# A change to a kernel

A Trainium2 kernel in raw Bass. Each change is traced through the code before it is run; then its result is given, and at the end why.

## The inputs

From the reference program:

~~~python
kernel_name = 'mk_decoder_preln_d1_seqx_r2_480bf8'
~~~

The reference program's inputs, by name, type and shape:

~~~text
x: float32 [8, 1024, 512]
ctx_1024: float32 [8, 64, 512]
mask_BxS2_ik0: int32 [8, 64]
L0_attn_t_k: float32 [512, 512]
L0_attn_t_v: float32 [512, 512]
L0_attn_t_q: float32 [512, 512]
L0_attn_W1: float32 [128, 512]
L0_attn_b1: float32 [128]
L0_attn_W2: float32 [512, 128]
L0_attn_b2: float32 [512]
L0_xattn_Wq: float32 [512, 512]
L0_xattn_bq: float32 [512]
L0_xattn_Wk: float32 [512, 512]
L0_xattn_bk: float32 [512]
L0_xattn_Wv: float32 [512, 512]
L0_xattn_bv: float32 [512]
L0_ffn_W1: float32 [2048, 512]
L0_ffn_b1: float32 [2048]
L0_ffn_W2: float32 [512, 2048]
L0_ffn_b2: float32 [512]
~~~

## The kernel

This version passes the check below. Parts that the changes do not touch are left out, as marked.

~~~python
import math
from contextlib import ExitStack
import concourse.bass as bass
from concourse import mybir
F32, F16, BF16, F8, I32 = (mybir.dt.float32, mybir.dt.float16, mybir.dt.bfloat16, mybir.dt.float8e4, mybir.dt.int32)
ALU = mybir.AluOpType
ACT = mybir.ActivationFunctionType
AX = mybir.AxisListType
P = 128
B, N, D = 8, 1024, 512
HID = 128
HEADS, W, KEYS = 16, 32, 64
FF = 4 * D
C = D // P
G2, T4 = 2, 4
GT = T4 * P
TILES = G2 * T4
FCH = FF // P
PAIRS = HEADS // 2
WSCALE = 256.0
# ... lines 21 to 29 left out
NAT = 2 * HID + 2
HALF = FF * D // P // 2
HT_AT = TILES * 2 * NAT * 2
DPT_AT = HT_AT + 4096
GP_AT = DPT_AT + 4096
S3_AT = HT_AT + 2560
HF_AT = (GP_AT + C * NAT * 4 + 63) // 64 * 64
ARENA = HF_AT + FCH // 2 * 2 * GT * 2
RINGS = {"M": 4, "O": 2, "T": 2, "S": 3}
USES = {
    "D": {}, "K": {"M": 4}, "KQ": {"M": 4}, "DT": {"M": 4}, "TQT": {"M": 4}, "W1T": {"M": 1}, "AINIT": {"M": 2},
    "W2T0": {"M": 1}, "WQT": {"M": 4}, "WKT": {"M": 4}, "WVT": {"M": 4}, "CTXT": {"M": 4}, "KCTX": {"M": 4},
    "VCTX": {"M": 4}, "FW": {}, "ABS": {}, "MEAN": {"M": 1}, "TERa": {}, "TERb": {},
    "X0": {}, "X1": {}, "KV": {},
    "L1a": {}, "L1b": {"S": 4}, "PRE": {"M": 1}, "PRG": {}, "DHp": {"M": 2}, "DHg": {},
    "S": {"M": 5}, "U1": {"M": 4}, "U2": {"M": 1}, "U3": {"M": 2}, "A3P": {"M": 1, "S": 1},
# ... lines 46 to 69 stand in the diff
class Use:
    def __init__(self, slot, before, full, done):
        self.slot, self.before, self.full, self.done = slot, before, full, done
        self.reused = not (isinstance(before, int) and before == 0)
class Phase:
    def __init__(self, order, base):
# ... lines 76 to 78 left out
        for unit in order:
# ... lines 80 to 95 left out
def build(nc, x, ctx_in, mask, t_k, t_v, t_q, w1, b1, w2, b2, wq, bq, wk, bk, wv, bv, fw1, fb1, fw2, fb2, out):
    setup = Phase(SETUP, {r: [0] * n for r, n in RINGS.items()})
    first = Phase(FIRST, setup.after(1))
    body = Phase(BODY, first.after(1))
    last = Phase(LAST, body.after(B - 1))
    with ExitStack() as stack:
        def sb(name, shape, dt):
            return stack.enter_context(nc.sbuf_tensor(name, shape, dt))
        def sem(name):
            return stack.enter_context(nc.semaphore(name))
# ... lines 106 to 113 left out
        psO = stack.enter_context(nc.psum_tensor("psO", [P, 2, 512], F32))
# ... lines 115 to 120 left out
        fw2T = sb("fw2T", [P, FCH, D], F8)
        tqT = sb("tqT", [P, 2, C, D], F16)
# ... lines 123 to 133 left out
        w2T32, w2T16 = sb("w2T32", [P, D], F32), sb("w2T16", [P, 2, D], F16)
# ... lines 135 to 138 left out
        xin = sb("xin", [P, TILES, D], F32)
        x1 = sb("x1", [P, TILES, D], F32)
        xn1 = sb("xn1", [P, 2, TILES, D], F16)
        xT1 = sb("xT1", [P, 2 * C, N], F16)
        xnX = sb("xnX", [P, 2, T4, D], F16)
        xTF = sb("xTF", [P, 2 * C, GT], F16)
        arena = sb("arena", [P, ARENA // 2], F16)
# ... lines 146 to 158 left out
        def part(buf, start, shape, dt, rows=P):
# ... lines 160 to 176 left out
        fw2f = fw2T[:, :, :].rearrange("p a d -> p (a d)").bitcast(F32)
        un, ee = part(arena, 0, [G2, GT], F32), part(arena, 4096, [G2, GT], F32)
        nat = part(arena, 0, [TILES, 2, NAT], F16)
        hT, dpT = part(arena, HT_AT, [G2, 2, GT], F16), part(arena, DPT_AT, [G2, 2, GT], F16)
        sxb, s4b = part(arena, HT_AT, [C, P], F32), part(arena, HT_AT + 2048, [P], F32)
        tb, tw = part(arena, DPT_AT, [D], F32), part(arena, DPT_AT + 2048, [D], F32)
# ... lines 183 to 189 stand in the diff
        gT0 = part(arena, 0, [GT], BF16, rows=HEADS)
        xTQ, qs = [xTQ0, xTF], [qs0, part(xnXf, 0, [2, C, GT], F16)]
        gT = [gT0, part(xTFf, 0, [GT], BF16, rows=HEADS)]
        obuf = part(arena, GP_AT + 2048, [2, 8, W], F32)
        es = part(xn1f, 0, [2, PAIRS, GT], F16)
        def at_side(places, ph, g):
            return places[0 if ph is last else g]
        hF = part(arena, HF_AT, [FCH // 2, 2, GT], F16)
# ... lines 198 to 213 left out
        full = {r: [sem(f"{r}{i}_filled") for i in range(n)] for r, n in RINGS.items() if r != "S"}
        done = {r: [sem(f"{r}{i}_emptied") for i in range(n)] for r, n in RINGS.items() if r != "S"}
        staged = sem("xhat_staged")
        hi_done = sem("hi_done")
        split = sem("split_done")
# ... lines 219 to 225 left out
        out_stored = [sem(f"out_stored{t}") for t in range(TILES)]
# ... lines 227 to 247 left out
        xa_done = sem("x_plus_b2")
        o_done = sem("attn_added")
        xf_done = sem("x_plus_fb2")
# ... lines 251 to 254 left out
        def use(ph, unit, ring, i):
            slot, nth = ph.place[unit, ring, i]
            before = ph.start(ring, slot) + nth
            if ring == "S":
                return Use(slot, before, None, split)
            return Use(slot, before, full[ring][slot], done[ring][slot])
        def held(eng, waits):
            for sm, n in waits:
                eng.wait_ge(sm, n)
            eng.sem_inc(passed, 1)
# ... lines 265 to 279 left out
        def _(sp):
            rows = "(j p) d -> p j d"
            def load_x(b, g):
                sp.dma_start(xin[:, g * T4:(g + 1) * T4, :],
                             x[b, g * GT:(g + 1) * GT, :].rearrange("(t p) d -> p t d", p=P)).then_inc(x_loaded[g], 16)
# ... lines 285 to 320 left out
            for b in range(B):
                half = (b % 2) * KEYS
                sp.dma_start(v_scr[b], vs[half:half + KEYS, b // 2, :, :]).then_inc(scr_stored, 16)
# ... lines 324 to 344 left out
            def load_ffn(ph, b, g):
                w = (fw1 if g == 0 else fw2).rearrange("(m p) d -> p m d", p=P)
                m, d = (FCH, D) if g == 0 else (C, FF)
                for half in range(2):
# ... lines 349 to 353 left out
                    sp.dma_start(ffs[half ^ g].rearrange("p (m d) -> p m d", d=d),
                                 w[:, half * m // 2:(half + 1) * m // 2, :]).then_inc(ld[f"fw{g + 1}_{half}"], 16)
            def load_group(g):
                def unit(ph, b, _):
                    if g == 0:
                        for s in range(2):
                            sp.wait_ge(done["O"][s], ph.start("O", s))
                    load_x(b, g)
                return unit
            def load_d(ph, b, g):
                u = use(ph, ("U1", 0), "M", 1)
                sp.wait_ge(u.full, u.before + 1)
                sp.dma_start(dd[:, :, :], dn_scr).then_inc(dd_loaded, 16)
            def load_dt(ph, b, g):
                if ph is not setup:
# ... lines 369 to 384 stand in the diff
        def _(pe):
            mm = nc.tensor.matmul
            def acquire(u):
                if u.reused:
                    pe.wait_ge(u.done, u.before)
            def transposed(name, src, ready, ident=None):
                def unit(ph, b, g):
                    pe.wait_ge(idents, 6)
                    pe.wait_ge(*ready)
                    for c in range(C):
                        u = use(ph, (name, 0), "M", c)
                        acquire(u)
                        for j in range(C):
                            i = nc.tensor.transpose(psM[:, u.slot, j * P:(j + 1) * P],
                                                    src[:, j, c * P:(c + 1) * P], id32[:, :])
                        i.then_inc(u.full, 1)
                return unit
            def gram(name, right, ready):
                def unit(ph, b, g):
                    pe.wait_ge(ld["tk"], 16)
                    pe.wait_ge(*ready)
                    for c in range(C):
                        u = use(ph, (name, 0), "M", c)
                        acquire(u)
                        for j in range(C):
                            i = mm(psM[:, u.slot, :], tk[:, j, c * P:(c + 1) * P], right[:, j, :],
                                   start=(j == 0), stop=(j == C - 1))
                        i.then_inc(u.full, 1)
# ... lines 413 to 490 left out
                def unit(ph, b, g):
                    for k in range(2):
                        t = first_tile + k
                        u = use(ph, (name, g), "T", k)
                        acquire(u)
                        s = use(setup if ph is first and ln == "L1b" else ph, (ln, g), "S", t)
                        pe.wait_ge(split, s.before + 1)
                        for k in range(2 * C):
                            i = nc.tensor.transpose(psT[:, u.slot, k * P:(k + 1) * P],
                                                    src(g, t, k // C)[:, (k % C) * P:(k % C + 1) * P], id16[:, :])
                        i.then_inc(u.full, 1)
                return unit
            def triple(dst, lhs, rhs, chunks, opened=False, closes=True):
                n = 0
                for c in range(chunks):
                    for l, r in PASSES:
                        n += 1
                        i = mm(dst, lhs(l, c), rhs(r, c), start=(n == 1 and not opened),
                               stop=(closes and n == 3 * chunks))
                return i
# ... lines 511 to 533 left out
            def residual_h(ph, b, g):
                for k in range(G2):
                    u = use(ph, ("DHp", 0), "M", k)
                    pe.wait_ge(h_split, 2 * b + k + 1)
                    triple(psM[:, u.slot, :], lambda l, c: G16[:, l, :], lambda r, c: hT[:, k, r, :], 1,
                           opened=True).then_inc(u.full, 1)
            def h_transposes(name, first_tile):
                def unit(ph, b, g):
                    for i in range(2):
                        t = first_tile + i
                        if t % T4 == 0:
                            pe.wait_ge(dp_split, 2 * b + t // T4 + 1)
# ... lines 546 to 552 left out
            def sums(ph, b, g):
# ... lines 554 to 582 left out
            def update(ph, b, g):
# ... lines 584 to 593 left out
                mm(psM[:, u.slot, :], s3[:, 0:HID], w2T32[:, :], start=False, stop=True).then_inc(u.full, 1)
# ... lines 595 to 599 left out
                mm(psM[:, u.slot, :], s4b, w2T32[:, :], start=False, stop=True).then_inc(u.full, 1)
                chunked(use(ph, ("U1", 0), "M", 2), kk, lambda j: s12[:, j, 0:HID], C)
                chunked(use(ph, ("U1", 0), "M", 3), kq, lambda j: s12[:, j, 0:HID], C)
            def new_w2(ph, b, g):
# ... lines 604 to 609 left out
            def new_pg(ph, b, g):
# ... lines 611 to 621 left out
                for j in range(C):
                    i = mm(psM[:, u.slot, 0:HID], new[:, j, :], new[:, j, :], start=(j == 0), stop=(j == C - 1))
                i.then_inc(u.full, 1)
            def pre2(ph, b, g):
                pe.wait_ge(u1, (b + 1) * U1_STEPS)
                u = use(ph, ("A3P", g), "M", 0)
# ... lines 628 to 650 stand in the diff
                    if first_chunk == 0:
                        in_sbuf(ph, ("T2b", g))
                    for k in range(2):
                        m = first_chunk + k
                        u = use(ph, (name, g), "M", k)
                        acquire(u)
                        triple(psM[:, u.slot, :], lambda l, c: wqT[:, l, c, m * P:(m + 1) * P],
                               lambda r, c: at_side(xTQ, ph, g)[:, r * C + c, :], C).then_inc(u.full, 1)
                return unit
            def guard(name, first_tile):
                def unit(ph, c_, g):
                    if first_tile == 0:
                        if g == 0:
                            pe.wait_ge(ctx_loaded, 160 * c_ + 160)
                        s = use(ph, ("Qb", g), "S", 1)
                        pe.wait_ge(split, s.before + 1)
# ... lines 667 to 687 left out
            def scores(name, first_pair):
                def unit(ph, c_, g):
                    u = use(ph, ("GT", g), "T", 0)
                    pe.wait_ge(u.done, u.before + 1)
                    for k in range(4):
                        q = first_pair + k
                        m, half = q // 2, slice((q % 2) * P, (q % 2 + 1) * P)
                        u = use(ph, (name, g), "M", k)
                        acquire(u)
                        triple(psM[:, u.slot, :], lambda l, c: kbd[:, l, m, half], lambda r, c: at_side(qs, ph, g)[:, r, m, :], 1,
                               closes=False)
# ... lines 699 to 701 left out
            def weighted_values(name, first_tile):
                def unit(ph, c_, g):
                    for k in range(4):
# ... lines 705 to 708 left out
                        for j in range(4):
                            q = 4 * i + j
                            if t == 0:
                                s = use(ph, ("STa" if q < 4 else "STb", g), "S", q % 4)
                                pe.wait_ge(split, s.before + 1)
# ... lines 714 to 719 left out
            def ffn1(name, first_chunk):
                def unit(ph, c_, g):
                    for k in range(4):
                        f = first_chunk + k
                        u = use(ph, (name, g), "M", k)
                        waits = [(u.done, u.before)]
                        if f == 0 and g == 0:
                            waits += [(done["T"][s], ph.start("T", s)) for s in range(2)]
                        elif f == 0:
                            for t in range(2):
                                tr = use(ph, ("T3b", g), "T", t)
                                waits.append((tr.done, tr.before + 1))
                        held(pe, waits)
                        for c in range(C):
                            for hl in range(2):
                                i = mm(psM[:, u.slot, :], fw1T[:, c, f * P:(f + 1) * P], xTF[:, hl * C + c, :],
# ... lines 736 to 759 stand in the diff
                "DT": transposed("DT", dn, (d_ready, 1)), "TQT": transposed("TQT", tq, (ld["tq"], 16)),
                "WQT": transposed("WQT", wqs, (ld["wq"], 16)), "WKT": transposed("WKT", wks, (ld["wk"], 16)),
                "WVT": transposed("WVT", wvs, (ld["wv"], 16)), "CTXT": transposed("CTXT", ctxs, (ld["ctx"], 16)),
                "W1T": w1_transposed, "AINIT": a_init, "W2T0": w2_transposed, "KCTX": keys, "VCTX": values,
                "MEAN": mean, "TTa": ternary("TTa", 0), "TTb": ternary("TTb", 1),
                "T1a": tile_transposes("L1b", "T1a", 0, lambda g, t, hl: xn1[:, hl, g * T4 + t, :]),
                "T1b": tile_transposes("L1b", "T1b", 2, lambda g, t, hl: xn1[:, hl, g * T4 + t, :]),
                "T2a": tile_transposes("L2b", "T2a", 0, lambda g, t, hl: xnX[:, hl, t, :]),
                "T2b": tile_transposes("L2b", "T2b", 2, lambda g, t, hl: xnX[:, hl, t, :]),
                "T3a": tile_transposes("L3b", "T3a", 0, lambda g, t, hl: xnX[:, hl, t, :]),
# ... lines 770 to 782 stand in the diff
            activation = nc.scalar.activation
            def copied(name, dst):
                def unit(ph, b, g):
                    if name == "CTXT":
                        act.wait_ge(ld["small"], 112)
                    if name == "K":
                        act.wait_ge(scr_stored, STORED)
                    if name == "KQ":
                        act.wait_ge(v_split, C)
                    for c in range(C):
                        u = use(ph, (name, 0), "M", c)
                        act.wait_ge(u.full, u.before + 1)
                        activation(dst[:, c, :], psM[:, u.slot, :], ACT.Copy).then_inc(u.done, 1)
                return unit
            def weight_hi(name, dst):
                def unit(ph, b, g):
                    for c in range(C):
                        u = use(ph, (name, 0), "M", c)
                        act.wait_ge(u.full, u.before + 1)
                        activation(dst[:, HI, c, :], psM[:, u.slot, :], ACT.Copy, scale=WSCALE).then_inc(wt_hi, 1)
                return unit
            def one_block(name, dst):
                def unit(ph, b, g):
                    u = use(ph, (name, 0), "M", 0)
                    act.wait_ge(u.full, u.before + 1)
                    activation(dst, psM[:, u.slot, :].rearrange("p (j h) -> p j h", j=C), ACT.Copy).then_inc(u.done, 1)
                return unit
            def magnitudes(ph, b, g):
# ... lines 811 to 815 left out
                for half in range(2):
                    act.wait_ge(ld[f"fw{g + 1}_{half}"], 16)
                    if g + half:
                        act.wait_ge(abs_done, 2 * g + half)
                    activation(tern, ffs[half ^ g], ACT.Abs, accum_out=asum[:, g, half:half + 1]).then_inc(abs_done, 1)
# ... lines 821 to 834 left out
            def stage_free(ph, unit, i):
                s = use(ph, unit, "S", i)
                if not (isinstance(s.before, int) and s.before < RINGS["S"]):
                    act.wait_ge(split, s.before - (RINGS["S"] - 1))
                return stage[:, s.slot, :]
            def normalized(k, name, src):
                def unit(ph, b, g):
                    act.wait_ge(lnp[k], LN_STEPS * (2 * b + g + 1))
                    for t in range(T4):
                        dst = stage_free(ph, (name, g), t)
                        activation(dst, src[:, g * T4 + t, :], ACT.Identity, bias=nm[:, k, g, t:t + 1],
                                   scale=rs[:, k, g, t:t + 1]).then_inc(staged, 1)
                return unit
            def collect(name, first_tile, dst):
                def unit(ph, b, g):
                    for k in range(2):
                        t = first_tile + k
                        u = use(ph, (name, g), "T", k)
                        act.wait_ge(u.full, u.before + 1)
                        activation(dst(ph, g)[:, :, t * P:(t + 1) * P],
                                   psT[:, u.slot, :].rearrange("p (a d) -> p a d", d=P), ACT.Copy).then_inc(u.done, 1)
# ... lines 856 to 866 left out
                def unit(ph, b, g):
                    for k in range(2):
                        u = use(ph, (name, 0), "T", k)
                        act.wait_ge(u.full, u.before + 1)
                        activation(nat[:, first_tile + k, :, 0:2 * HID],
                                   psT[:, u.slot, 0:4 * P].rearrange("p (a d) -> p a d", a=2), ACT.Copy).then_inc(u.done, 1)
                return unit
            def new_hidden(ph, b, g):
# ... lines 875 to 878 left out
            def queries(name, first_chunk):
                def unit(ph, c_, g):
                    for k in range(2):
                        m = first_chunk + k
                        u = use(ph, (name, g), "M", k)
                        act.wait_ge(u.full, u.before + 1)
                        dst = stage_free(ph, (name, g), k)
                        activation(dst, psM[:, u.slot, :], ACT.Identity, bias=bqc[:, m:m + 1],
                                   scale=1.0 / WSCALE).then_inc(u.done, 1)
                return unit
# ... lines 889 to 893 left out
                def unit(ph, c_, g):
                    for k in range(4):
                        u = use(ph, (name, g), "M", k)
                        act.wait_ge(u.full, u.before + 1)
                        dst = stage_free(ph, (name, g), k)
                        activation(dst, psM[:, u.slot, :], ACT.Exp, bias=mbc[:, :], scale=1.0 / SQW).then_inc(u.done, 1)
                return unit
            def ffn_hidden(name, first_chunk):
                def unit(ph, c_, g):
                    for k in range(4):
                        f = first_chunk + k
                        u = use(ph, (name, g), "M", k)
                        act.wait_ge(u.full, u.before + 1)
                        dst = stage_free(ph, (name, g), k)
                        activation(dst, psM[:, u.slot, :], ACT.Gelu, bias=fb1c[:, f:f + 1]).then_inc(u.done, 1)
# ... lines 909 to 954 left out
                def unit(ph, b, g):
                    tt, at = nc.gpsimd.tensor_tensor, LN_STEPS * (2 * b + g)
                    pool.wait_ge(stats[k], 2 * b + g + 1)
                    tt(ve[:, k, :], mv[:, k, :, 1], eps[:, :], ALU.add).then_inc(lnp[k], 1)
                    tt(nm[:, k, g, :], mv[:, k, :, 0], minus1[:, :], ALU.mult).then_inc(lnp[k], 1)
                    pool.wait_ge(lnp[k], at + 1)
                    tt(rs[:, k, g, :], ve[:, k, :], neghalf[:, :], ALU.pow).then_inc(lnp[k], 1)
                    pool.wait_ge(lnp[k], at + 3)
                    tt(nm[:, k, g, :], nm[:, k, g, :], rs[:, k, g, :], ALU.mult).then_inc(lnp[k], 1)
# ... lines 964 to 971 left out
                def unit(ph, c_, g):
                    for k in range(4):
                        u = use(ph, (name, g), "O", k)
                        pool.wait_ge(u.done, u.before + 1)
                        xt = x1[:, g * T4 + first_tile + k // 2, k % 2 * 256:(k % 2 + 1) * 256]
                        nc.gpsimd.tensor_tensor(xt, xt, obuf[:, k % 2, :, :].rearrange("p h w -> p (h w)"),
                                                ALU.add).then_inc(o_done, 1)
# ... lines 979 to 988 left out
        def _(dve):
# ... lines 990 to 1010 left out
                def unit(ph, b, g):
                    for c in range(C):
                        u = use(ph, (name, 0), "M", c)
                        weights_seen[0] += 1
                        dve.wait_ge(wt_hi, weights_seen[0])
                        v.scalar_tensor_tensor(out=dst[:, LO, c, :], in0=psM[:, u.slot, :], scalar=WSCALE,
                                               in1=dst[:, HI, c, :], op0=ALU.mult, op1=ALU.subtract).then_inc(u.done, 1)
# ... lines 1018 to 1020 left out
            def a_init(ph, b, g):
                dve.wait_ge(ld["small"], 112)
                step = 0
                for k, (f32, f16, scale) in enumerate(((A32, A16, 1.0), (Aq32, Aq16, WSCALE))):
# ... lines 1025 to 1028 left out
                    v.tensor_scalar(f16[:, HI], f32[:, :, :], scale, None, ALU.mult).then_inc(init, 1)
                    dve.wait_ge(init, step + 1)
                    v.scalar_tensor_tensor(out=f16[:, LO], in0=f32[:, :, :], scalar=scale, in1=f16[:, HI],
                                           op0=ALU.mult, op1=ALU.subtract).then_inc(init, 1)
                    step += 2
            def w2_init(ph, b, g):
# ... lines 1035 to 1038 left out
                v.tensor_scalar(w2T16[:, HI], w2T32[:, :], WSCALE, None, ALU.mult).then_inc(init, 1)
                dve.wait_ge(init, 5)
                v.scalar_tensor_tensor(out=w2T16[:, LO], in0=w2T32[:, :], scalar=WSCALE, in1=w2T16[:, HI],
                                       op0=ALU.mult, op1=ALU.subtract).then_inc(init, 1)
# ... lines 1043 to 1045 left out
            def new_pg(ph, b, g):
# ... lines 1047 to 1059 left out
            def keys(ph, b, g):
                dve.wait_ge(mr_stored, 16)
                for m in range(C):
                    u = use(ph, ("KCTX", 0), "M", m)
                    dve.wait_ge(u.full, u.before + 1)
                    v.tensor_scalar(kTs[:, HI, m, :], psM[:, u.slot, :], bkc[:, m:m + 1], None, ALU.add).then_inc(kv_hi, 1)
                    dve.wait_ge(kv_hi, m + 1)
                    v.scalar_tensor_tensor(out=kTs[:, LO, m, :], in0=psM[:, u.slot, :], scalar=bkc[:, m:m + 1],
                                           in1=kTs[:, HI, m, :], op0=ALU.add, op1=ALU.subtract).then_inc(u.done, 1)
            def values(ph, b, g):
                for r in range(C):
# ... lines 1071 to 1074 left out
                    v.tensor_tensor(v32, psM[:, u.slot, :], bvb, ALU.add).then_inc(u.done, 1)
# ... lines 1076 to 1079 left out
            def threshold(ph, b, g):
# ... lines 1081 to 1085 left out
                v.tensor_scalar(thr[:, g, 1:2], thr[:, g, 0:1], 0.5, None, ALU.mult).then_inc(thr_step, 1)
                v.tensor_scalar(thr[:, g, 2:3], thr[:, g, 0:1], -0.5, None, ALU.mult).then_inc(thr_step, 1)
# ... lines 1088 to 1100 left out
            def split_stage(s, hi, lo):
                src = stage[:, s.slot, :]
                v.tensor_copy(hi, src).then_inc(hi_done, 1)
                dve.wait_ge(hi_done, s.before + 1)
                v.tensor_tensor(lo, src, hi, ALU.subtract).then_inc(split, 1)
            def moments(k, name, src):
                def unit(ph, b, g):
                    if name == "L1a":
                        dve.wait_ge(x_loaded[g], 16 * b + 16)
# ... lines 1110 to 1117 stand in the diff
                            dve.wait_ge(done["O"][s], ph.start("O", s))
                    for t in range(T4):
                        i = v.bn_stats(st[:, k, t, :], src[:, g * T4 + t, :])
                    i.then_inc(bn[k], 1)
                    held(dve, [(bn[k], 2 * b + g + 1)])
                    for t in range(T4):
# ... lines 1124 to 1127 left out
                def unit(ph, b, g):
                    if ph is first and name == "L2b":
                        dve.wait_ge(scr_stored, STORED)
                    for t in range(T4):
                        dve.wait_ge(staged, staged_before(ph, (name, g)) + t + 1)
                        split_stage(use(ph, (name, g), "S", t), dst(g, t, HI), dst(g, t, LO))
# ... lines 1134 to 1143 left out
            def hidden(ph, b, g):
                u = use(ph, ("PRE", g), "M", 0)
                dve.wait_ge(u.full, u.before + 1)
                v.tensor_scalar(un[:, g, :], psM[:, u.slot, :], b1c[:, :], None, ALU.add).then_inc(u.done, 1)
                dve.wait_ge(u.done, u.before + 1)
                v.tensor_tensor(ee[:, g, :], un[:, g, :], un[:, g, :], ALU.mult).then_inc(u_step, 1)
                dve.wait_ge(u_step, 6 * b + 3 * g + 1)
                v.tensor_scalar(ee[:, g, :], ee[:, g, :], TINY * TINY, 4 * TINY, ALU.is_le, ALU.mult).then_inc(u_step, 1)
                dve.wait_ge(u_step, 6 * b + 3 * g + 2)
                v.tensor_tensor(un[:, g, :], ee[:, g, :], un[:, g, :], ALU.add).then_inc(u_step, 1)
# ... lines 1154 to 1160 left out
                v.tensor_tensor(ru[:, g, :], gp[:, g, :], ru[:, g, :], ALU.mult).then_inc(ru_step, 1)
            def slope(ph, b, g):
                dve.wait_ge(ru_step, 4 * b + 4)
                for k in range(G2):
                    dve.wait_ge(e_step, 4 * b + k + 3)
                    v.scalar_tensor_tensor(out=ee[:, k, :], in0=ee[:, k, :], scalar=INV_SQRT_2PI, in1=un[:, k, :],
                                           op0=ALU.mult, op1=ALU.mult).then_inc(gp_step, 1)
                    dve.wait_ge(gp_step, 2 * b + k + 1)
                    v.tensor_tensor(gp[:, k, :], ru[:, k, :], ee[:, k, :], ALU.add).then_inc(gp_ready, 1)
            def hidden_gradient(ph, b, g):
                dve.wait_ge(gp_ready, 2 * b + 2)
                v.memset(nat[:, :, HI, 2 * HID:2 * HID + 2], 1.0).then_inc(ones_set, 1)
                if ph is body:
                    dve.wait_ge(u1, b * U1_STEPS)
                for k in range(G2):
                    u = use(ph, ("DHp", 0), "M", k)
                    dve.wait_ge(u.full, u.before + 1)
                    v.scalar_tensor_tensor(out=gp[:, k, :], in0=psM[:, u.slot, :], scalar=cc[:, :], in1=gp[:, k, :],
                                           op0=ALU.add, op1=ALU.mult).then_inc(u.done, 1)
# ... lines 1180 to 1183 left out
            def sums(ph, b, g):
# ... lines 1185 to 1187 left out
                v.tensor_copy(s3[:, HID + 2:HID + 3], psM[:, u.slot, HID + 2:HID + 3]).then_inc(u.done, 1)
                dve.wait_ge(u.done, u.before + 1)
                v.tensor_copy(s4b, s3[:, HID:HID + 1].broadcast_to([P, P])).then_inc(bc_ready, 1)
                for c in range(C):
                    u = use(ph, ("S", 0), "M", 1 + c)
                    dve.wait_ge(u.full, u.before + 1)
                    v.tensor_copy(s12[:, c, 0:2 * HID + 1], psM[:, u.slot, 0:2 * HID + 1]).then_inc(u.done, 1)
                dve.wait_ge(u.done, u.before + 1)
                v.tensor_copy(sxb, s12[:, :, 2 * HID:2 * HID + 1].broadcast_to([P, C, P])).then_inc(bc_ready, 1)
            def update(ph, b, g):
# ... lines 1198 to 1200 left out
                v.scalar_tensor_tensor(out=tw, in0=b2b[:, :], scalar=s3[:, HID:HID + 1], in1=psM[:, m[0].slot, :],
                                       op0=ALU.mult, op1=ALU.add).then_inc(m[0].done, 1)
                dve.wait_ge(m[1].full, m[1].before + 1)
                v.scalar_tensor_tensor(out=tb, in0=b2b[:, :], scalar=float(N), in1=psM[:, m[1].slot, :],
                                       op0=ALU.mult, op1=ALU.add).then_inc(m[1].done, 1)
                dve.wait_ge(m[0].done, m[0].before + 1)
                v.scalar_tensor_tensor(out=w2T32[:, :], in0=tw, scalar=-ETA, in1=w2T32[:, :], op0=ALU.mult,
                                       op1=ALU.add).then_inc(u1, 1)
                dve.wait_ge(m[1].done, m[1].before + 1)
                v.scalar_tensor_tensor(out=b2b[:, :], in0=tb, scalar=-ETA, in1=b2b[:, :], op0=ALU.mult,
                                       op1=ALU.add).then_inc(u1, 1)
                v.scalar_tensor_tensor(out=b1c[:, :], in0=s3[:, HID + 2:HID + 3], scalar=-ETA, in1=b1c[:, :],
                                       op0=ALU.mult, op1=ALU.add).then_inc(u1, 1)
                dve.wait_ge(u1, at + 2)
                v.tensor_scalar(w2T16[:, HI], w2T32[:, :], WSCALE, None, ALU.mult).then_inc(u1, 1)
                v.tensor_tensor_reduce(out=tw, in0=w2T32[:, :], in1=b2b[:, :], scale=1.0, scalar=0.0, op0=ALU.mult,
                                       op1=ALU.add, accum_out=cc[:, :]).then_inc(u1, 1)
                dve.wait_ge(u1, at + 4)
                v.scalar_tensor_tensor(out=w2T16[:, LO], in0=w2T32[:, :], scalar=WSCALE, in1=w2T16[:, HI],
                                       op0=ALU.mult, op1=ALU.subtract).then_inc(u1, 1)
                for k, (f32, f16, scale) in enumerate(((A32, A16, 1.0), (Aq32, Aq16, WSCALE))):
                    r = m[2 + k]
                    dve.wait_ge(r.full, r.before + 1)
                    v.scalar_tensor_tensor(out=flat(f32[:, :, :]), in0=psM[:, r.slot, :], scalar=-ETA,
                                           in1=flat(f32[:, :, :]), op0=ALU.mult, op1=ALU.add).then_inc(r.done, 1)
                    dve.wait_ge(r.done, r.before + 1)
                    v.tensor_scalar(f16[:, HI], f32[:, :, :], scale, None, ALU.mult).then_inc(u1, 1)
                    dve.wait_ge(u1, at + 7 + 2 * k)
                    v.scalar_tensor_tensor(out=f16[:, LO], in0=f32[:, :, :], scalar=scale, in1=f16[:, HI],
                                           op0=ALU.mult, op1=ALU.subtract).then_inc(u1, 1)
            def new_hidden(ph, b, g):
# ... lines 1232 to 1248 stand in the diff
                    for k in range(2):
                        m = first_chunk + k
                        u = use(ph, (name, g), "M", k)
                        dve.wait_ge(u.done, u.before + 1)
                        split_stage(use(ph, (name, g), "S", k), at_side(qs, ph, g)[:, HI, m, :], at_side(qs, ph, g)[:, LO, m, :])
                return unit
            def guard(name, first_tile):
                def unit(ph, c_, g):
                    for k in range(4):
                        u = use(ph, (name, g), "O", k)
                        dve.wait_ge(u.full, u.before + 1)
                        v.tensor_reduce(gm[:, first_tile + k // 2, (k % 2) * 8:(k % 2) * 8 + 8],
                                        psO[:, u.slot, :].rearrange("p (h k) -> p h k", k=KEYS), AX.X,
                                        ALU.max).then_inc(u.done, 1)
                return unit
            def exponentials(name, first_pair):
                def unit(ph, c_, g):
                    for k in range(4):
                        u = use(ph, (name, g), "M", k)
                        dve.wait_ge(u.done, u.before + 1)
                        split_stage(use(ph, (name, g), "S", k), es[:, HI, first_pair + k, :], es[:, LO, first_pair + k, :])
                return unit
            def normalize(name, first_tile):
                def unit(ph, c_, g):
                    for k in range(4):
# ... lines 1274 to 1278 left out
                        dve.wait_ge(rd, 16 * c_ + 8 * g + nth + 1)
                        if nth >= 2:
                            dve.wait_ge(o_done, 16 * c_ + 8 * g + nth - 1)
                        v.tensor_tensor(obuf[:, i, :, :], heads[:, :, 0:W],
                                        rden[:, i, :].rearrange("p (h a) -> p h a", a=1).broadcast_to([P, 8, W]),
                                        ALU.mult).then_inc(u.done, 1)
                return unit
            def ffn_hidden(name, first_chunk):
                def unit(ph, c_, g):
                    for k in range(4):
                        u = use(ph, (name, g), "M", k)
                        f = (first_chunk + k) % (FCH // 2)
# ... lines 1291 to 1308 stand in the diff
                "WQT": weight_lo("WQT", wqT), "KCTX": keys, "VCTX": values, "MEAN": threshold,
                "TERa": ternary("TERa", 0), "TERb": ternary("TERb", 1),
                "L1a": moments(0, "L1a", xin), "L2a": moments(1, "L2a", x1), "L3a": moments(2, "L3a", x1),
                "L1b": normalized("L1b", lambda g, t, hl: xn1[:, hl, g * T4 + t, :]),
# ... lines 1313 to 1326 stand in the diff
        "L0_xattn_bv", "L0_ffn_W1", "L0_ffn_b1", "L0_ffn_W2", "L0_ffn_b2"]
def kernel(**inputs):
    import numpy as _np
    import concourse.bacc as _bacc
    from concourse import mybir as _mybir
    from concourse.bass_utils import run_bass_kernel_spmd as _run
    nc = _bacc.Bacc("TRN2", target_bir_lowering=False, num_devices=1)
    arrays, args = {}, []
    for name in _INS:
        a = _np.ascontiguousarray(inputs[name])
        arrays[f"in_{name}_dram"] = a
        args.append(nc.dram_tensor(f"in_{name}_dram", a.shape, _mybir.dt.from_np(a.dtype), kind="ExternalInput").ap())
    args.append(nc.dram_tensor("out_0_dram", (B, N, D), F32, kind="ExternalOutput").ap())
# ... lines 1340 to 1342 left out
~~~

## The check

Each version is built for the chip and then run in the instruction-level simulator with its race detector on. The run must end, and the outputs must be finite and agree with the reference within bounds. A version can fail by a data race, a semaphore race, a deadlock, NaN or inf, wrong values, a read of memory that it has not written, or a refusal by the build. The simulator fills memory that was never written with NaN and refuses most reads of bytes that still belong to an earlier tile.

## Change 1, to the kernel above

~~~diff
--- before.py
+++ after.py
@@ -46,24 +46,28 @@
     "L2a": {}, "L2b": {"S": 4}, "GT": {"T": 1}, "L3a": {}, "L3b": {"S": 4},
 }
 for k in "ab":
-    USES |= {"TT" + k: {"T": 4}, "T1" + k: {"T": 2}, "T2" + k: {"T": 2}, "T3" + k: {"T": 2}, "A3O" + k: {"O": 2}, "Q" + k: {"M": 2, "S": 2},
+    USES |= {"TT" + k: {"T": 4}, "T1" + k: {"T": 2}, "T2" + k: {"T": 2}, "T3" + k: {"T": 2}, "Q" + k: {"M": 2, "S": 2},
              "GUARD" + k: {"O": 4}, "ST" + k: {"M": 4, "S": 4}, "PV" + k: {"O": 4}}
 for k in "abcd":
-    USES |= {"HT" + k: {"T": 2}, "F1" + k: {"M": 4, "S": 4}, "F2" + k: {"O": 2}}
+    USES |= {"HT" + k: {"T": 2}, "A3O" + k: {"O": 1}, "F1" + k: {"M": 4, "S": 4}}
+for k in "abcdefgh":
+    USES |= {"F2" + k: {"O": 1}}
 def schedule(text):
     return [(name, int(g or 0)) for name, _, g in (word.partition(".") for word in text.split())]
 SETUP = schedule("D W1T AINIT L1a.0 W2T0 U3 L1b.0 CTXT WKT T1a.0 WVT T1b.0 WQT DT L1a.1 L1b.1")
-FIRST = schedule("KCTX T1a.1 T1b.1 PRE.0 PRE.1 PRG VCTX DHp DHg HTa HTb HTc HTd S FW.0 K ABS.0 KQ MEAN.0 "
-                 "TERa.0 U1 TTa.0 U2 TERb.0 TQT U3 TTb.0 FW.1 KV A3P.0 A3Oa.0 A3Ob.0 L2a.0 L2b.0 ABS.1 A3P.1 T2a.0 "
-                 "A3Oa.1 T2b.0 A3Ob.1 Qa.0 Qb.0 MEAN.1 GUARDa.0 GUARDb.0 TERa.1 GT.0 TTa.1 STa.0 STb.0 TERb.1 PVa.0 PVb.0 "
-                 "L3a.0 TTb.1 L3b.0 T3a.0 T3b.0")
-BODY = schedule("X0 X1 L2a.1 F1a.0 L2b.1 F1b.0 L1a.0 F2a.0 L1b.0 F2b.0 T1a.0 L1a.1 F1c.0 T1b.0 L1b.1 F1d.0 T1a.1 PRE.0 "
-                "T1b.1 T2a.1 PRE.1 T2b.1 PRG DHp Qa.1 F2c.0 DHg Qb.1 HTa GUARDa.1 HTb GUARDb.1 HTc HTd S GT.1 U1 STa.1 "
-                "STb.1 A3P.0 A3Oa.0 PVa.1 PVb.1 KV L3a.1 F2d.0 L3b.1 A3Ob.0 U2 T3a.1 T3b.1 U3 L2a.0 F1a.1 L2b.0 F1b.1 "
-                "T2a.0 F2a.1 T2b.0 Qa.0 Qb.0 F2b.1 GUARDa.0 GUARDb.0 F1c.1 GT.0 F1d.1 STa.0 STb.0 F2c.1 PVa.0 PVb.0 "
-                "L3a.0 A3P.1 L3b.0 F2d.1 T3a.0 A3Oa.1 T3b.0 A3Ob.1")
-LAST = schedule("L2a.1 F1a.0 L2b.1 F1b.0 T2a.1 F2a.0 T2b.1 Qa.1 Qb.1 F2b.0 GUARDa.1 GUARDb.1 F1c.0 GT.1 F1d.0 STa.1 STb.1 "
-                "F2c.0 PVa.1 PVb.1 L3a.1 L3b.1 F2d.0 T3a.1 T3b.1 F1a.1 F1b.1 F2a.1 F2b.1 F1c.1 F1d.1 F2c.1 F2d.1")
+FIRST = schedule("KCTX T1a.1 T1b.1 PRE.0 PRE.1 PRG VCTX DHp DHg HTa HTb HTc HTd S FW.0 K ABS.0 KQ MEAN.0 TERa.0 U1 TTa.0 "
+                 "TQT U2 U3 A3P.0 TERb.0 A3Oa.0 A3Ob.0 TTb.0 FW.1 KV A3Oc.0 A3Od.0 L2a.0 A3P.1 L2b.0 A3Oa.1 A3Ob.1 ABS.1 "
+                 "T2a.0 A3Oc.1 T2b.0 A3Od.1 Qa.0 Qb.0 MEAN.1 GUARDa.0 GUARDb.0 TERa.1 GT.0 TTa.1 STa.0 STb.0 TERb.1 PVa.0 "
+                 "PVb.0 L3a.0 TTb.1 L3b.0 T3a.0 T3b.0")
+BODY = schedule("X0 X1 L2a.1 F1a.0 L1a.0 F1b.0 L1b.0 F2a.0 F2b.0 L2b.1 F2c.0 F2d.0 T1a.0 L1a.1 F1c.0 T1b.0 L1b.1 F1d.0 "
+                "T1a.1 PRE.0 T1b.1 F2e.0 T2a.1 PRE.1 T2b.1 PRG DHp Qa.1 DHg F2f.0 Qb.1 HTa F2g.0 HTb GUARDa.1 HTc GUARDb.1 "
+                "HTd S GT.1 U1 STa.1 STb.1 A3P.0 A3Oa.0 PVa.1 A3Ob.0 PVb.1 KV F2h.0 L3a.1 A3Oc.0 L3b.1 U2 A3Od.0 T3a.1 U3 "
+                "T3b.1 L2a.0 F1a.1 L2b.0 F1b.1 T2a.0 F2a.1 F2b.1 T2b.0 F2c.1 Qa.0 Qb.0 F2d.1 GUARDa.0 GUARDb.0 F1c.1 GT.0 "
+                "F1d.1 STa.0 STb.0 F2e.1 F2f.1 PVa.0 A3P.1 PVb.0 L3a.0 F2g.1 F2h.1 L3b.0 A3Oa.1 A3Ob.1 T3a.0 A3Oc.1 T3b.0 "
+                "A3Od.1")
+LAST = schedule("L2a.1 F1a.0 L2b.1 F1b.0 T2a.1 F2a.0 F2b.0 T2b.1 F2c.0 Qa.1 Qb.1 F2d.0 GUARDa.1 GUARDb.1 F1c.0 GT.1 F1d.0 "
+                "STa.1 STb.1 F2e.0 F2f.0 PVa.1 PVb.1 L3a.1 F2g.0 L3b.1 F2h.0 T3a.1 T3b.1 F1a.1 F1b.1 F2a.1 F2b.1 F2c.1 "
+                "F2d.1 F1c.1 F1d.1 F2e.1 F2f.1 F2g.1 F2h.1")
 BEHIND = {u for u in BODY if u[0][:2] in ("F1", "F2")}
 BEHIND |= {u for u in BODY if u[1] == 1 and u[0].rstrip("ab") in ("L2", "T2", "Q", "GUARD", "GT", "ST",
                                                                 "PV", "L3", "T3")}
@@ -183,7 +187,7 @@
         gp = part(arena, GP_AT, [G2, GT], F32)
         ru = part(arena, DPT_AT, [G2, GT], F32)
         s12 = part(arena, GP_AT, [C, NAT], F32)
-        w2n = part(arena, GP_AT, [C, HID], F32)
+        w2n = part(arena, HT_AT, [C, HID], F32)
         h2 = part(arena, GP_AT, [2, GT], F16)
         s3 = part(arena, S3_AT, [132], F32)
         xTQ0, qs0 = part(arena, 0, [2 * C, GT], F16), part(arena, 8192, [2, C, GT], F16)
@@ -369,16 +373,15 @@
                     u = use(ph, ("U3", 0), "M", 0)
                     sp.wait_ge(u.full, u.before + 1)
                     sp.dma_start(dd[:, :, :], dt_scr).then_inc(dd_loaded, 16)
-            def store_out(tiles):
+            def store_out(name, t):
                 def unit(ph, c, g):
-                    for k, t in enumerate(tiles):
-                        u = use(ph, ("F2c" if t < 2 else "F2d", g), "O", k)
-                        sp.wait_ge(u.done, u.before + 1)
-                        sp.dma_start(out[c, g * GT + t * P:g * GT + (t + 1) * P, :],
-                                     x1[:, g * T4 + t, :]).then_inc(out_stored[g * T4 + t], 16)
+                    u = use(ph, (name, g), "O", 0)
+                    sp.wait_ge(u.done, u.before + 1)
+                    sp.dma_start(out[c, g * GT + t * P:g * GT + (t + 1) * P, :],
+                                 x1[:, g * T4 + t, :]).then_inc(out_stored[g * T4 + t], 16)
                 return unit
             run(sp, {"KV": load_keys, "FW": load_ffn, "X0": load_group(0), "X1": load_group(1), "U1": load_d,
-                     "U3": load_dt, "F2c": store_out((0, 1)), "F2d": store_out((2, 3))})
+                     "U3": load_dt, **{"F2" + k: store_out("F2" + k, t) for t, k in enumerate("efgh")}})
             for t in range(TILES):
                 sp.wait_ge(out_stored[t], 16 * B)
         @block.tensor
@@ -628,23 +631,21 @@
                 acquire(u)
                 triple(psM[:, u.slot, :], lambda l, c: Aq16[:, l, c, :],
                        lambda r, c: xT1[:, r * C + c, g * GT:(g + 1) * GT], C).then_inc(u.full, 1)
-            def mlp_out(name, first_tile):
-                def unit(ph, b, g):
-                    for c in range(C if ph is first and g + first_tile == 0 else 0):
+            def mlp_out(name, t):
+                def unit(ph, b, g):
+                    for c in range(C if ph is first and g + t == 0 else 0):
                         u = use(ph, ("TQT", 0), "M", c)
                         pe.wait_ge(u.done, u.before + 1)
-                    for k in range(2):
-                        t = first_tile + k
-                        u = use(ph, (name, g), "O", k)
-                        acquire(u)
-                        tok = slice(g * GT + t * P, g * GT + (t + 1) * P)
-                        triple(psO[:, u.slot, :], lambda l, c: xT1[:, l * C + c, tok], lambda r, c: tqT[:, r, c, :], C,
-                               closes=False)
-                        if t == 0:
-                            s = use(ph, ("A3P", g), "S", 0)
-                            pe.wait_ge(split, s.before + 1)
-                        triple(psO[:, u.slot, :], lambda l, c: h2[:, l, t * P:(t + 1) * P],
-                               lambda r, c: w2T16[:, r, :], 1, opened=True).then_inc(u.full, 1)
+                    u = use(ph, (name, g), "O", 0)
+                    acquire(u)
+                    tok = slice(g * GT + t * P, g * GT + (t + 1) * P)
+                    triple(psO[:, u.slot, :], lambda l, c: xT1[:, l * C + c, tok], lambda r, c: tqT[:, r, c, :], C,
+                           closes=False)
+                    if t == 0:
+                        s = use(ph, ("A3P", g), "S", 0)
+                        pe.wait_ge(split, s.before + 1)
+                    triple(psO[:, u.slot, :], lambda l, c: h2[:, l, t * P:(t + 1) * P],
+                           lambda r, c: w2T16[:, r, :], 1, opened=True).then_inc(u.full, 1)
                 return unit
             def queries(name, first_chunk):
                 def unit(ph, c_, g):
@@ -736,24 +737,22 @@
                                        start=(c == 0 and hl == 0), stop=(c == C - 1 and hl == 1))
                         i.then_inc(u.full, 1)
                 return unit
-            def ffn2(name, half, first_tile):
-                def unit(ph, c_, g):
-                    for k in range(2):
-                        t = first_tile + k
-                        u = use(ph, (name, g), "O", k)
-                        for f in range(FCH // 2):
-                            waits = [(u.done, u.before)] if f == 0 else []
-                            if t == 0:
-                                chunk = ("F1" + "abcd"[2 * half + f // 4], g)
-                                s = use(ph, chunk, "S", f % 4)
-                                waits.append((split, s.before + 1))
-                            if waits:
-                                held(pe, waits)
-                            for hl in range(2):
-                                i = mm(psO[:, u.slot, :], hF[:, f, hl, t * P:(t + 1) * P],
-                                       fw2T[:, half * FCH // 2 + f, :], start=(f == 0 and hl == 0),
-                                       stop=(f == FCH // 2 - 1 and hl == 1))
-                        i.then_inc(u.full, 1)
+            def ffn2(name, half, t):
+                def unit(ph, c_, g):
+                    u = use(ph, (name, g), "O", 0)
+                    for f in range(FCH // 2):
+                        waits = [(u.done, u.before)] if f == 0 else []
+                        if t == 0:
+                            chunk = ("F1" + "abcd"[2 * half + f // 4], g)
+                            s = use(ph, chunk, "S", f % 4)
+                            waits.append((split, s.before + 1))
+                        if waits:
+                            held(pe, waits)
+                        for hl in range(2):
+                            i = mm(psO[:, u.slot, :], hF[:, f, hl, t * P:(t + 1) * P],
+                                   fw2T[:, half * FCH // 2 + f, :], start=(f == 0 and hl == 0),
+                                   stop=(f == FCH // 2 - 1 and hl == 1))
+                    i.then_inc(u.full, 1)
                 return unit
             run(pe, {
                 "K": gram("K", tk, (ld["tk"], 16)), "KQ": gram("KQ", tq, (ld["tq"], 16)),
@@ -770,13 +769,13 @@
                 "T3b": tile_transposes("L3b", "T3b", 2, lambda g, t, hl: xnX[:, hl, t, :]),
                 "PRE": pre, "DHp": residual, "DHg": residual_h, "HTa": h_transposes("HTa", 0),
                 "HTb": h_transposes("HTb", 2), "HTc": h_transposes("HTc", 4), "HTd": h_transposes("HTd", 6),
-                "S": sums, "U1": update, "U2": new_w2, "U3": new_pg, "A3P": pre2, "A3Oa": mlp_out("A3Oa", 0),
-                "A3Ob": mlp_out("A3Ob", 2), "Qa": queries("Qa", 0), "Qb": queries("Qb", 2),
+                "S": sums, "U1": update, "U2": new_w2, "U3": new_pg, "A3P": pre2, "Qa": queries("Qa", 0), "Qb": queries("Qb", 2),
                 "GUARDa": guard("GUARDa", 0), "GUARDb": guard("GUARDb", 2), "GT": guard_transposes,
                 "STa": scores("STa", 0), "STb": scores("STb", 4), "PVa": weighted_values("PVa", 0),
                 "PVb": weighted_values("PVb", 2),
                 "F1a": ffn1("F1a", 0), "F1b": ffn1("F1b", 4), "F1c": ffn1("F1c", 8), "F1d": ffn1("F1d", 12),
-                "F2a": ffn2("F2a", 0, 0), "F2b": ffn2("F2b", 0, 2), "F2c": ffn2("F2c", 1, 0), "F2d": ffn2("F2d", 1, 2),
+                **{"A3O" + k: mlp_out("A3O" + k, t) for t, k in enumerate("abcd")},
+                **{"F2" + k: ffn2("F2" + k, i // T4, i % T4) for i, k in enumerate("abcdefgh")},
             })
         @block.scalar
         def _(act):
@@ -1110,8 +1109,8 @@
                     elif name == "L3a":
                         dve.wait_ge(o_done, 16 * b + 8 * g + 8)
                     elif g == 0:
-                        for t in range(2):
-                            u = use(ph, ("A3Ob", 0), "O", t)
+                        for q in "cd":
+                            u = use(ph, ("A3O" + q, 0), "O", 0)
                             dve.wait_ge(u.done, u.before + 1)
                     else:
                         for s in range(2):
@@ -1232,17 +1231,16 @@
                 u = use(ph, ("A3P", g), "M", 0)
                 dve.wait_ge(u.done, u.before + 1)
                 split_stage(use(ph, ("A3P", g), "S", 0), h2[:, HI, :], h2[:, LO, :])
-            def add_mlp(name, first_tile):
-                def unit(ph, b, g):
-                    for k in range(2):
-                        tile = g * T4 + first_tile + k
-                        u = use(ph, (name, g), "O", k)
-                        dve.wait_ge(u.full, u.before + 1)
-                        dve.wait_ge(xa_done, TILES * b + tile + 1)
-                        if ph is body:
-                            dve.wait_ge(out_stored[tile], 16 * b)
-                        v.scalar_tensor_tensor(out=x1[:, tile, :], in0=psO[:, u.slot, :], scalar=1.0 / WSCALE,
-                                               in1=xin[:, tile, :], op0=ALU.mult, op1=ALU.add).then_inc(u.done, 1)
+            def add_mlp(name, t):
+                def unit(ph, b, g):
+                    tile = g * T4 + t
+                    u = use(ph, (name, g), "O", 0)
+                    dve.wait_ge(u.full, u.before + 1)
+                    dve.wait_ge(xa_done, TILES * b + tile + 1)
+                    if ph is body:
+                        dve.wait_ge(out_stored[tile], 16 * b)
+                    v.scalar_tensor_tensor(out=x1[:, tile, :], in0=psO[:, u.slot, :], scalar=1.0 / WSCALE,
+                                           in1=xin[:, tile, :], op0=ALU.mult, op1=ALU.add).then_inc(u.done, 1)
                 return unit
             def queries(name, first_chunk):
                 def unit(ph, c_, g):
@@ -1291,18 +1289,17 @@
                         dve.wait_ge(u.done, u.before + 1)
                         split_stage(use(ph, (name, g), "S", k), hF[:, f, HI, :], hF[:, f, LO, :])
                 return unit
-            def add_ffn(name, half, first_tile):
-                def unit(ph, c_, g):
-                    for k in range(2):
-                        tile = g * T4 + first_tile + k
-                        u = use(ph, (name, g), "O", k)
-                        dve.wait_ge(u.full, u.before + 1)
-                        if half == 0:
-                            dve.wait_ge(xf_done, TILES * c_ + tile + 1)
-                        else:
-                            before = use(ph, ("F2a" if first_tile == 0 else "F2b", g), "O", k)
-                            dve.wait_ge(before.done, before.before + 1)
-                        v.tensor_tensor(x1[:, tile, :], psO[:, u.slot, :], x1[:, tile, :], ALU.add).then_inc(u.done, 1)
+            def add_ffn(name, half, t):
+                def unit(ph, c_, g):
+                    tile = g * T4 + t
+                    u = use(ph, (name, g), "O", 0)
+                    dve.wait_ge(u.full, u.before + 1)
+                    if half == 0:
+                        dve.wait_ge(xf_done, TILES * c_ + tile + 1)
+                    else:
+                        before = use(ph, ("F2" + "abcd"[t], g), "O", 0)
+                        dve.wait_ge(before.done, before.before + 1)
+                    v.tensor_tensor(x1[:, tile, :], psO[:, u.slot, :], x1[:, tile, :], ALU.add).then_inc(u.done, 1)
                 return unit
             run(dve, {
                 "D": d_matrix, "DT": masks, "TQT": weight_lo("TQT", tqT), "AINIT": a_init, "W2T0": w2_init, "U3": new_pg,
@@ -1313,14 +1310,14 @@
                 "L2b": normalized("L2b", lambda g, t, hl: xnX[:, hl, t, :]),
                 "L3b": normalized("L3b", lambda g, t, hl: xnX[:, hl, t, :]),
                 "PRE": hidden, "PRG": slope, "DHg": hidden_gradient, "S": sums, "U1": update,
-                "A3P": new_hidden, "A3Oa": add_mlp("A3Oa", 0), "A3Ob": add_mlp("A3Ob", 2),
+                "A3P": new_hidden,
                 "Qa": queries("Qa", 0), "Qb": queries("Qb", 2), "GUARDa": guard("GUARDa", 0), "GUARDb": guard("GUARDb", 2),
                 "STa": exponentials("STa", 0), "STb": exponentials("STb", 4), "PVa": normalize("PVa", 0),
                 "PVb": normalize("PVb", 2),
                 "F1a": ffn_hidden("F1a", 0), "F1b": ffn_hidden("F1b", 4), "F1c": ffn_hidden("F1c", 8),
                 "F1d": ffn_hidden("F1d", 12),
-                "F2a": add_ffn("F2a", 0, 0), "F2b": add_ffn("F2b", 0, 2), "F2c": add_ffn("F2c", 1, 0),
-                "F2d": add_ffn("F2d", 1, 2),
+                **{"A3O" + k: add_mlp("A3O" + k, t) for t, k in enumerate("abcd")},
+                **{"F2" + k: add_ffn("F2" + k, i // T4, i % T4) for i, k in enumerate("abcdefgh")},
             })
 _INS = ["x", "ctx_1024", "mask_BxS2_ik0", "L0_attn_t_k", "L0_attn_t_v", "L0_attn_t_q", "L0_attn_W1", "L0_attn_b1",
         "L0_attn_W2", "L0_attn_b2", "L0_xattn_Wq", "L0_xattn_bq", "L0_xattn_Wk", "L0_xattn_bk", "L0_xattn_Wv",
~~~

### Trace

1. The hunks in order.
 - `USES` and schedules: `A3O` becomes four units and `F2` eight, each `{"O": 1}`. FIRST, BODY and LAST are reordered.
 - `w2n` moves from `GP_AT` to `HT_AT`, 2048 bytes.
 - SP `store_out`: one tile per unit, F2e to F2h, `out_stored`.
 - PE `mlp_out` and `ffn2`: one tile per unit, psO, ring O. The PE table follows.
 - DVE L2a with g == 0 waits on A3Oc and A3Od.
 - DVE `add_mlp` and `add_ffn`: one tile each, x1, xin, psO. The DVE table follows.

2. Names and indices. `enumerate("abcd")` gives A3Oa..A3Od t = 0..3. `i // T4, i % T4` gives F2a..d half 0 and F2e..h half 1, with t = 0..3. Each `use(ph, (name, g), "O", 0)` matches a count of 1. In `add_ffn`, F2g has t = 2 and waits on F2c, the half-0 use of the same tile. `enumerate("efgh")` stores the same tile. BODY uses O 8 + 16 + 16 + 16 = 56 times and FIRST 8 + 8 + 8 = 24, as before. `BEHIND` matches on the first two letters, so all new F2 names keep the earlier batch index. No index is off.

3. Arena bytes. NAT = 258, so HT_AT = 8*2*258*2 = 8256, DPT_AT = 12352, GP_AT = 16448. New `w2n` covers 8256..10304. `sxb` covers exactly 8256..10304, `s4b` starts at 10304 and `s3` at 10816. `hT` covers 8256..12352. `qs0` covers 8192..16384. So `w2n` now shares bytes with `sxb`, `hT` and `qs0`, and no longer with `h2` (16448..18496). The arena size is unchanged.

4. Does filling `w2n` clobber a live `sxb` or `hT`? The filling line of U2 is left out; its role follows from PE `new_w2` and a copy of that result. PE runs residual_h, HT, S and U1 before U2 in FIRST and BODY. U1's last listed matmuls come before U2's, and the Trainium skill's TensorE page says matmuls start and complete in program order. A write gated on U2's PSUM result therefore follows every `sxb` and `hT` read. `s3` and `s4b` are not overlapped at all.

5. Who overwrites `w2n` next? PE reads it in U3 (`new[:, j, :]`). In BODY, T2a.0 and Qa.0 come after U3. DVE's write to `qs0` waits `u.done` of Qa.0, which follows PE's Q matmuls, hence U3's reads. The next batch's `hT` follows its PRE matmuls, also later on PE. g = 1 queries in BODY use `xnXf`, not `qs0`. In LAST `at_side` picks `qs0`, but LAST has no U2. Closed. Setup also runs U3, and its source and staging buffers are in left-out lines, so that overlap cannot be examined.

6. Why does the move matter? BODY now reads A3P.0 A3Oa.0 ... A3Oc.0 L3b.1 U2 A3Od.0. `h2` is written at A3P.0 and A3Od.0 still reads it after U2. With `w2n` at GP_AT, U2 would have overwritten it; at HT_AT it cannot. `s12` at GP_AT is read in U1, and A3P's `h2` write waits a PE matmul after U1.

7. `h2` between groups. In FIRST, A3P.1 follows A3Od.0 on PE, and the DVE split waits A3P.1's `done`, so A3Od.0 has read. In BODY A3P.1 sits between PVa.0 and PVb.0; `obuf` starts at GP_AT + 2048 = 18496, exactly past `h2`. The next gp write comes after PRE of the next batch, behind A3Od.1 on PE.

8. x1 overwrite against stores. `add_mlp` waits `out_stored[tile] >= 16*b`. For b = 1 tile 0 needs 16, from F2e.0, which BODY places before A3Oa.0. F2f and F2g precede A3Ob and A3Oc; F2h.0 precedes A3Od.0. SP reaches F2h.0 after U1 and KV; KV's position is after PVb.1, and no printed wait there needs A3Od. For g = 1, F2h.1 precedes A3Oa.1. For b = 7 the value is 112 and the count is reached the same way. The final wait `16 * B` is met by the stores that include LAST. No cycle.

9. Does L2a.0 still see all four x1 tiles? It waits on A3Oc.0 and A3Od.0. In BODY no O use stands between them: "A3Oc.0 L3b.1 U2 A3Od.0". In FIRST they are separated only by nothing using O. If the two-slot ring alternates (the slot rule is left out, but the old code's two-use wait needed it too), they hold different slots, and each slot's `done` count covers the earlier A3Oa and A3Ob. For g = 1 the wait is `ph.start("O", s)` on both slots, which covers every A3O.1. Closed on that slot rule.

10. `hF` reuse. F1c writes the f % 8 entries of F1a. PE order in BODY: F2a.0 F2b.0 F2c.0 F2d.0, then F1c.0; F2d.1 before F1c.1; F2h.0 before F1a.1; F2h.1 before the next F1a.0. LAST has F2d.0 before F1c.0, F2h.0 before F1a.1 and F2d.1 before F1c.1. DVE's split waits the F1 result, so reads are finished. Only t == 0 units wait on `split`; F2a and F2e precede their siblings on PE.

11. xnX, xn1 and xTF under the reorder. L2b.1 in BODY has moved later, still after F1a.0, whose PE matmuls follow T3b.0's reads; DVE passes F1a's wait first. L2b.0 follows F1a.1 likewise. L1b.0 writes xn1, shared with `es`; F1a.0 on DVE again follows PVb.0's reads. STa.1 stays after S. T2a.1 writes xTF after F1d.0, T3a.0 after F1d.1, and LAST's T3a.1 after F1d.0. F1a.0's wait `ph.start("T", s)` is valid, since no T use precedes it in BODY or LAST.

12. PE `mlp_out`: the TQT wait fires only for first, g + t == 0, as A3Oa.0; TQT stands before it. A3Oa alone waits the A3P split, and b..d follow on PE. psO is taken through `acquire`, one accumulation group per bank, so no second `first_mm` intervenes before evacuation.

13. FIRST moves. TERb.0 and TTb.0 now lie among the A3O units, and ABS.1 later. FW.1 still follows TTb.0, and ABS.1 follows FW.1. Old FIRST already ran A3O before TERa.1, so x1 and h2 were not ternary scratch then; the scratch addresses are left out. SP's order U1, U3, FW.1, KV is kept. Pool's table is left out; the old A3Oa and A3Ob names both survive.

14. Weighing: no fault is found. The riskiest new access is U2's fill of `w2n` over `sxb`, `hT` and `qs0`; it closes by PE program order, U1's `mm(psM[:, u.slot, :], s4b, ...)` ahead of U2 and U3 ahead of Qa.0. The remaining doubt lies in setup staging and the left-out Pool table. The forecast is a pass.

Verdict before the run: it passes the check (chance of passing: 82 in 100).

### Result

The version passed the check.

## Why change 1 passed

A near version failed with a data race:

~~~text
RaceCondition: Single-core race (core 0)
WRITE(arena) without proper synchronization with prior op READ(arena) which is PE instruction #2011, but this WRITE is only synchronized with PE instructions through #1997.
Prior Instruction I-2974 :  PE Matmult out=[dt.float32@psO_set+512:[[1024, 128], [1, 512]]] in=[dt.float16@w2T16_set+512:[[1024, 128], [1, 512]], dt.float16@arena_set+8608:[[18496, 128], [1, 128]]] start_tensor_calc=False stop_tensor_calc=False tile_size=(128, 128) tile_position=(0, 0) 
[cut]
~~~

From that version to this one:

~~~diff
--- before.py
+++ after.py
@@ -188,5 +188,5 @@
         ru = part(arena, DPT_AT, [G2, GT], F32)
         s12 = part(arena, GP_AT, [C, NAT], F32)
-        w2n = part(arena, GP_AT, [C, HID], F32)
+        w2n = part(arena, HT_AT, [C, HID], F32)
         h2 = part(arena, GP_AT, [2, GT], F16)
         s3 = part(arena, S3_AT, [132], F32)
~~~

The riskiest spot is BODY's order "A3Oc.0 L3b.1 U2 A3Od.0". A3P.0 has already filled `h2`, at bytes 16448 to 18496, and A3Od.0 still reads it after U2. The line that keeps this right is `w2n = part(arena, HT_AT, [C, HID], F32)`: bytes 8256 to 10304, clear of `h2`.

The near version differs only in that line, with `GP_AT`, where `w2n` and `h2` coincide. Its message names a PE read at `arena_set+8608`, byte 17216, which is 16448 + 768: the HI half of `h2`, tile 3, hence A3Od. The output `psO_set+512` is O slot 1, as ring alternation gives for A3Od.0 in BODY. The writer is cut; likely it is the fill of `w2n` after U2. It is ordered behind PE only through #1997, while the read is #2011. FIRST cannot show this, since there U2 and U3 precede A3P.0.

At `HT_AT` the older tenants are done: U1's matmuls precede U2 on PE, and the next `qs0` write waits for Qa.0, which follows U3. The deciding rule is in the message: a write must be synchronized with earlier reads of the same bytes. The Trainium skill's TensorE page, by which matmuls complete in program order, carries the closure. The chip was not run.

The trace in hindsight. The forecast was right. Step 6 decided it: it names the A3Od.0 read of `h2` after U2, and the near run confirms that collision. Steps 3 to 5 closed the new address.

Step 13 is false in "TERb.0 and TTb.0 now lie among the A3O units": TERb.0 stands before A3Oa.0, just after A3P.0; only TTb.0 lies among them. Its inference that `h2` was not ternary scratch does not follow either: in the old FIRST, A3Ob.1, the last reader of `h2` there, stands before TERa.1, so only `x1` was still live at that point.

Step 9 leaned on an unseen slot rule; the message's slot 1 for A3Od.0 fits alternation, 27 O uses into BODY. Step 4 inferred the left-out fill of U2. Steps 5 and 13 left setup staging, ternary scratch and the Pool table open; the pass settles these for the simulator only.

To carry over. When one unit of a schedule is split and another unit lands between its parts, check that the scratch written after the intruder does not share bytes with what the later parts still read.
